# A change to a kernel

A Trainium2 kernel in raw Bass. Each change is traced through the code before it is run; then its result is given, and at the end why.

## The inputs

From the reference program:

~~~python
kernel_name = 'mk_metaformer_d1_conv_nchw256_r4_d8863b'
~~~

The reference program's inputs, by name, type and shape:

~~~text
x: float32 [16, 64, 56, 56]
L0_conv_weight: float32 [64, 64, 3, 3]
L0_conv_bias: float32 [64]
L0_ffn_W_gat: float32 [64, 16]
L0_ffn_att_src: float32 [4, 4]
L0_ffn_att_dst: float32 [4, 4]
L0_ffn_b_gat: float32 [16]
L0_ffn_ln_gamma: float32 [16]
L0_ffn_ln_beta: float32 [16]
L0_ffn_W1: float32 [4, 64, 128]
L0_ffn_b1: float32 [4, 128]
L0_ffn_W2: float32 [4, 128, 64]
L0_ffn_b2: float32 [4, 64]
L0_ffn_edge_index: int32 [2, 262144]
~~~

## The kernel

This version passes the check below. Parts that the changes do not touch are left out, as marked.

~~~python
from contextlib import ExitStack, contextmanager
import concourse.bass as bass
from concourse import mybir
F32 = mybir.dt.float32
BF16 = mybir.dt.bfloat16
F16 = mybir.dt.float16
I32 = mybir.dt.int32
U32 = mybir.dt.uint32
U16 = mybir.dt.uint16
ALU = mybir.AluOpType
ACT = mybir.ActivationFunctionType
AX = mybir.AxisListType
P = 128
B, CH, HGT, WID = 16, 64, 56, 56
# ... lines 15 to 20 left out
M = B * HGT * WID
# ... lines 22 to 29 left out
assert QCHUNKS * QGROUPS == GROUPS_P
# ... lines 31 to 36 left out
HEADS, DIM = 4, 4
FEAT = HEADS * DIM
ROW = FEAT + 2 * HEADS
VALS = FEAT + HEADS
BLK = 1024
BLK_BITS, LO_BITS = 10, 7
HI = BLK // P
NB = M // BLK
NQ = M // P
# ... lines 46 to 53 left out
U = 4
UNIT_RUN_BITS = 7
UG = 4
G = UG * U
BUFS = 4
UNROLL = 4
MAX_UNITS = (EDGES + SG * NB * (RUN - 1) + NB * (U * P - RUN)) // (U * P)
NG = -(-MAX_UNITS // UG)
TILES = NG * G
ID_W = -(-NG * UG // P)
PLACES = TILES // RUN
ALL_PLACES = PLACES + SG * RUN_COLS
assert 1 << RUN_BITS == RUN and 1 << UNIT_RUN_BITS == U * P // RUN == P
# ... lines 67 to 71 left out
class Signal:
    def __init__(self, sem):
        self.sem, self.base, self.k = sem, 0, 0
    @property
    def value(self):
        return self.base + self.k
def link(eng, instr, sig):
    instr.then_inc(sig.sem, 1)
    sig.k += 1
    eng.wait_ge(sig.sem, sig.value)
def hold(eng, sem, value, turns):
    eng.wait_ge(sem, value)
    eng.sem_inc(turns, 1)
@contextmanager
def rolled(eng, start, stop, sig, per_trip):
    first = sig.value
    with eng.Fori(start, stop) as i:
        sig.base, sig.k = (i - start) * per_trip + first, 0
        yield i
        assert sig.k == per_trip, sig.k
    sig.base, sig.k = first + (stop - start) * per_trip, 0
def build(nc, x, conv_w, conv_b, w_gat, att_src, att_dst, b_gat, ln_g, ln_b, w1, b1, w2, b2, edges, out):
    ctx = ExitStack()
    with ctx:
        def sb(name, shape, dt=F32):
            return ctx.enter_context(nc.sbuf_tensor(name, shape, dt))
        def sems(names):
            return {n: ctx.enter_context(nc.semaphore(n)) for n in names.split()}
        def dram(name, shape, dt=F32):
            return nc.dram_tensor(name, shape, dt).ap()
        xn_d = dram("xn_d", [P * FLAT_P])
        xq_d = dram("xq_d", [P * FLAT_P], BF16)
        x1_d = dram("x1_d", [B * CHUNKS, P, CHUNK])
# ... lines 105 to 110 stand in the diff
        ident = sb("ident", [P, P])
        ident_h = sb("ident_h", [P, P], BF16)
        ones = sb("ones", [P, P])
        below = sb("below", [P, P])
        halves = sb("halves", [P, P])
        lane = sb("lane", [P, P])
        unit_no = sb("unit_no", [P, ID_W])
        zero_row = sb("zero_row", [P, 512])
        eps_c = sb("eps_c", [P, 1])
        eps_t = sb("eps_t", [P, 1])
        scratch_i = sb("scratch_i", [P, P], I32)
        cbias = sb("cbias", [P, 1])
        proj = sb("proj", [P, 2, ROW])
        att = sb("att", [P, 2, FEAT])
        attw = sb("attw", [P, FEAT])
        vecs = sb("vecs", [P, 3, FEAT])
# ... lines 127 to 133 left out
        C = ctx.enter_context(nc.psum_tensor("C", [P, 4, 512], F32))
        with ExitStack() as ph:
            def tb(name, shape, dt=F32):
                return ph.enter_context(nc.sbuf_tensor(name, shape, dt))
# ... lines 138 to 141 left out
            src = tb("src", [P, ECOLS], I32)
            dst = tb("dst", [P, ECOLS], I32)
            X, D = [], []
            for t, edge_t in ((X, src), (D, dst)):
                t.append(tb(f"pixels{len(X)}{len(D)}", [P, CHUNKS, CHUNK])[:])
# ... lines 147 to 151 left out
            rows = tb("rows", [TOK, TOK_TILES, 2 * ROW])
            QN = QGROUPS * GROUP
            F = [X[k].rearrange("p c n -> p (c n)")[:, 0:QN].rearrange("p (g e) -> p g e", e=GROUP) for k in range(2)]
# ... lines 155 to 179 left out
            units_i = tb("units_i", [P, NB], I32)
# ... lines 181 to 186 left out
            place_i = tb("place_i", [P, RUN_COLS], I32)
            place_p = tb("place_p", [P, RUN_COLS], I32)
            slots = tb("slots", [P, 2, RUN_COLS], U32)
# ... lines 190 to 192 left out
            unit_blk_i = tb("unit_blk_i", [P, ID_W], I32)
# ... lines 194 to 211 left out
            node_img = node_d.rearrange("(b s j l) f -> b s l j f", b=B, s=2, l=TOK)
            WEIGHT_LOADS = 2 + 2 + 2 + 2 + 3 + 2 + 1 + 1 + 2
            @block.sync
            def _(sp):
# ... lines 216 to 218 left out
                for h in range(2):
# ... lines 220 to 222 left out
                    sp.dma_start(proj[a:a + CH, h, 0:FEAT], w_gat).then_inc(s["weights_loaded"], 16)
                    sp.dma_start(w1s[a:a + CH], w1.rearrange("e d f -> d e f")).then_inc(s["weights_loaded"], 16)
                for k, v in enumerate((b_gat, ln_g, ln_b)):
                    sp.dma_start(vecs[:, k, :], v.rearrange("(k f) -> k f", k=1).broadcast_to([P, FEAT])).then_inc(s["weights_loaded"], 16)
                for k, v in enumerate((att_src, att_dst)):
                    sp.dma_start(att[:, k, :], v.rearrange("(k h) d -> k (h d)", k=1).broadcast_to([P, FEAT])).then_inc(s["weights_loaded"], 16)
# ... lines 229 to 234 left out
                def load_x(b, k):
                    for h in range(2):
                        sp.dma_start(X[k][h * CH:(h + 1) * CH].rearrange("p c n -> p (c n)"), pixels(x, b, h)).then_inc(s[f"x_loaded{k}"], 16)
# ... lines 238 to 270 left out
                def load_c(b, k):
                    for h in range(2):
# ... lines 273 to 275 left out
                        sp.dma_start(X[k][h * CH:(h + 1) * CH].rearrange("p c n -> p (c n)"), pixels(x, b, h)).then_inc(s[f"c_loaded{k}"], 16)
                def store_rows(b):
                    hold(sp, s["rows_ready"], b + 1, s["sp_turns"])
                    for h in range(2):
                        sp.dma_start(node_img[b, h], rows[:, :, h * ROW:(h + 1) * ROW]).then_inc(s["rows_stored"], 16)
                def store_pair(i, more):
                    for k in range(2):
                        b = i * 2 + k
                        hold(sp, s["summed"], b + 1, s["sp_turns"])
                        sp.dma_start(x1_d[bass.ds(b * CHUNKS, CHUNKS)].rearrange("c p n -> p c n"), X[k]).then_inc(s[f"x1_stored{k}"], 16)
# ... lines 286 to 288 left out
                        sp.dma_start(t_d[bass.ds(b * CHUNKS, CHUNKS)].rearrange("c p n -> p c n"), D[k]).then_inc(s[f"t_stored{k}"], 16)
# ... lines 290 to 305 left out
            def _(pool):
                step = Signal(s["pstep"])
# ... lines 308 to 459 left out
            def _(act):
# ... lines 461 to 463 left out
                def group_out(i, k):
# ... lines 465 to 467 left out
                    act.copy(run_slots[:, k].rearrange("p c v -> p v c"),
                             C[:, k, 0:FIELDS * SLOT_COLS].rearrange("p (v c) -> p v c", v=FIELDS)).then_inc(s["group_out"], 1)
                def deviations(eps, k, ready):
                    act.activation(dev[:].rearrange("p j h -> p (j h)"), C[0:TOK, k, VAR_AT:VAR_AT + 2 * TOK_TILES], ACT.Sqrt, bias=eps[0:TOK]).then_inc(ready, 1)
# ... lines 472 to 483 left out
                def rows_out(b):
# ... lines 485 to 487 left out
                    act.copy(rows[:].rearrange("p (k j) f -> p k (j f)", k=2), C[0:TOK, 2:4, 0:14 * ROW]).then_inc(s["rows_ready"], 1)
# ... lines 489 to 505 left out
            def _(dve):
                step = Signal(s["vstep"])
                def L(instr):
                    link(dve, instr, step)
# ... lines 510 to 565 left out
                L(dve.tensor_scalar(before, local[:, :, 0:NB].rearrange("p g b -> p b g"), float(RUN), -1.0, ALU.mult, ALU.add))
                L(dve.tensor_tensor(banks(flat_before), banks(flat_before), A[:, :, 0:n], ALU.add))
                L(dve.tensor_copy(jump[:, :, 0:1], before[:, :, 0:1]))
                L(dve.tensor_tensor(jump[:, :, 1:SG], before[:, :, 1:SG], before[:, :, 0:SG - 1], ALU.subtract))
                L(dve.tensor_tensor(jump[:, :, 1:SG], jump[:, :, 1:SG], count[:, :, 0:SG - 1], ALU.subtract))
                L(dve.memset(pos[:], 0.0))
                def count_up(b):
                    dve.tensor_scalar(mask_h[:], blk_h[:], lane[:, bass.ds(b, 1)], None, ALU.is_equal)
                    L(dve.tensor_copy(inj[:].rearrange("p (g t) -> p g t", g=SG)[:, :, 0], jump[:, bass.ds(b, 1), :].rearrange("p k g -> p (k g)")))
                    L(dve.tensor_tensor_scan(run[:], mask_h[:], inj[:], 0.0, ALU.add, ALU.add))
                    dve.sem_inc(s["dve_turns"], 1)
                def take_places():
                    L(dve.copy_predicated(pos[:], mask_h[:].bitcast(U16), run[:]))
                def one_hot_step(i, k, j):
                    g = i * 2 + k
                    if not (isinstance(g, int) and g == 0):
                        dve.wait_ge(s["step_sums"], g * 2 + j - 1)
                    cols = bass.ds((g * 2 + j) * STEP, STEP)
                    def over(v, n):
                        return v.rearrange("p (k t) -> p k t", k=1).broadcast_to([P, n, STEP])
                    L(dve.tensor_tensor(hot_lo[:, j], lane_h[:], over(slot_lo[:, cols], P), ALU.is_equal))
                    L(dve.tensor_tensor(hot_col, lane_h[:, 0:SLOT_COLS, :], over(slot_col[:, cols], SLOT_COLS), ALU.is_equal))
                def spread_step(i, k, j):
                    dve.tensor_tensor(wide_rec[:, j], hot_col.rearrange("p (k c) t -> p k c t", k=1).broadcast_to([P, FIELDS, SLOT_COLS, STEP]),
                                      rec[:, bass.ds(i * 4 + k * 2 + j, 1), :, :].rearrange("p k v t -> p v k t").broadcast_to([P, FIELDS, SLOT_COLS, STEP]),
                                      ALU.mult).then_inc(s["spread_steps"], 1)
                def group_places(i, k):
                    here = bass.ds(i * 2 + k, 1)
                    L(dve.tensor_tensor(reached[:], local[:, here, :].broadcast_to([P, RUN_COLS, BLKS]),
                                        run_no[:].rearrange("p (c k) -> p c k", k=1).broadcast_to([P, RUN_COLS, BLKS]), ALU.is_le))
                    L(dve.tensor_tensor(reached[:], reached[:], delta[:, here, :].broadcast_to([P, RUN_COLS, BLKS]), ALU.mult))
                    L(dve.tensor_reduce(place[:], reached[:], AX.X, ALU.add))
                    L(dve.tensor_tensor(place_i[:], place[:], run_no[:], ALU.add))
                    L(dve.tensor_scalar(place_p[:], place_i[:], P - 1, None, ALU.bitwise_and))
                    L(dve.tensor_scalar(place_i[:], place_i[:], LO_BITS, None, ALU.arith_shift_right))
                    if not (isinstance(i, int) and i == 0):
                        dve.wait_ge(sent[k], i * (RUN_COLS * 16))
                    dve.scalar_tensor_tensor(out=slots[:, k, :].bitcast(I32), in0=place_p[:], scalar=float(ALL_PLACES), in1=place_i[:],
                                             op0=ALU.mult, op1=ALU.add).then_inc(s["group_slots"], 1)
                SORT_LINKS = 2 * 2 + 6
                def quantise(vals, whole, quant, n):
                    def wide(v):
                        return v.rearrange("p (n k) -> p n k", k=1).broadcast_to([P, n, GROUP])
                    L(dve.tensor_reduce(gmax[:, 0:n], vals, AX.X, ALU.max, apply_absolute_value=True))
                    L(dve.tensor_scalar(gmax[:, 0:n], gmax[:, 0:n], TINY, None, ALU.max))
                    L(dve.tensor_scalar(gscale[:, 0:n].bitcast(I32), gmax[:, 0:n].bitcast(I32), EXP_BITS, None, ALU.bitwise_and))
                    L(dve.tensor_scalar(ginv[:, 0:n].bitcast(I32), gscale[:, 0:n].bitcast(I32), -1.0, float(INV_BITS), ALU.mult, ALU.add))
                    L(dve.tensor_scalar(ginv[:, 0:n], ginv[:, 0:n], 128.0, None, ALU.mult))
                    L(dve.tensor_scalar(gscale[:, 0:n], gscale[:, 0:n], 1.0 / 128.0, None, ALU.mult))
                    L(dve.tensor_tensor(vals, vals, wide(ginv[:, 0:n]), ALU.mult))
                    L(dve.tensor_scalar(vals, vals, MAGIC, MAGIC + 127.0, ALU.add, ALU.min))
                    L(dve.tensor_scalar(whole, vals, MAGIC - 128.0, MAGIC, ALU.max, ALU.subtract))
                    return dve.tensor_tensor(quant, whole, wide(gscale[:, 0:n]), ALU.mult)
# ... lines 619 to 627 left out
                for h in range(2):
                    a = slice(h * CH, (h + 1) * CH)
                    for k in range(2):
                        L(dve.tensor_tensor(attw[a, :], proj[a, h, 0:FEAT], att[a, k, :], ALU.mult))
                        L(dve.tensor_reduce(proj[a, h, FEAT + k * HEADS:FEAT + (k + 1) * HEADS],
                                            attw[a, :].rearrange("p (h d) -> p h d", h=HEADS), AX.X, ALU.add))
                dve.engine_nop().then_inc(s["w_blocks"], 1)
                dve.wait_ge(s["w_turned"], 1)
                L(dve.tensor_copy(cw_t[:, 0:8].rearrange("p (b t) o -> p b (t o)", b=2), C[:].bitcast(BF16)[:, 0:2, 0:512]))
                dve.tensor_copy(cw_t[:, 8], C[:].bitcast(BF16)[:, 2, 0:P]).then_inc(s["w_ready"], 1)
                per_image = 3
                def scale(t, by, done):
                    flat, split = t.rearrange("p c n -> p (c n)"), 3 * 4 * TOK
                    L(dve.tensor_tensor(flat[:, 0:split].rearrange("p (k n) -> p k n", k=3), flat[:, 0:split].rearrange("p (k n) -> p k n", k=3),
                                        by[:, 0:3, 0:4 * TOK], ALU.mult))
                    dve.tensor_tensor(flat[:, split:HALF], flat[:, split:HALF], by[:, 3, 0:HALF - split], ALU.mult).then_inc(done, 1)
                def norm_pair(i):
                    for k in range(2):
                        b = i * 2 + k
                        dve.wait_ge(s["mean_ready"], b + 1)
                        if not (isinstance(i, int) and i == 0):
                            dve.wait_ge(s[f"xn_stored{k}"], i * 32)
                        dve.tensor_tensor(D[k], X[k], A[:, :, 0:CHUNK], ALU.subtract).then_inc(s["centred"], 1)
# ... lines 651 to 658 left out
                        scale(D[k], C, s["normed"])
                        take_places()
                norm_pair(0)
                with rolled(dve, 1, B // 2, step, 2 * (1 + per_image * 3)) as i:
# ... lines 663 to 668 left out
                L(dve.tensor_scalar(rest_i, slot_i, RUN_BITS, P - 1, ALU.arith_shift_right, ALU.bitwise_and))
                L(dve.tensor_copy(slot_lo, rest_i))
                L(dve.tensor_scalar(rest_i, slot_i, RUN_BITS + LO_BITS, None, ALU.arith_shift_right))
                L(dve.tensor_scalar(slot_i, slot_i, RUN - 1, None, ALU.bitwise_and))
                L(dve.scalar_tensor_tensor(out=slot_col, in0=rest_i, scalar=float(RUN), in1=slot_i, op0=ALU.mult, op1=ALU.add))
                def quantise_chunk(i, k):
                    dve.wait_ge(s[f"f_loaded{k}"], i * 16 + 16)
                    if not (isinstance(i, int) and i == 0):
# ... lines 677 to 686 left out
                with rolled(dve, 1, QCHUNKS // 2, step, 2 * (9 + SORT_LINKS)) as i:
# ... lines 688 to 690 left out
                def image_pair(i, last=False):
                    for k in range(2):
# ... lines 693 to 697 left out
                        dve.scalar_tensor_tensor(out=X[k], in0=A[:, :, 0:CHUNK], scalar=cbias[:], in1=X[k],
                                                 op0=ALU.add, op1=ALU.add).then_inc(s["summed"], 1)
# ... lines 700 to 702 left out
                        if not (isinstance(i, int) and i == 0):
                            dve.wait_ge(s[f"t_stored{k}"], i * 16)
                        dve.tensor_tensor(D[k], X[k], A[:, :, 0:CHUNK], ALU.subtract).then_inc(s["centred2"], 1)
# ... lines 706 to 713 left out
                        scale(D[k], A, s["tokens_ready"])
                image_pair(0)
                with rolled(dve, 1, B // 2 - 1, step, 2 * (1 + SORT_LINKS)) as i:
                    image_pair(i)
                image_pair(B // 2 - 1, True)
        with ExitStack() as ph:
            def tb(name, shape, dt=F32):
                return ph.enter_context(nc.sbuf_tensor(name, shape, dt))
            nodes = tb("nodes", [P, NQ, ROW])
            acc = tb("acc", [P, NQ, VALS])
# ... lines 724 to 730 stand in the diff
            amax_d = tb("amax_d", [HEADS, HEADS])
            na = tb("na", [P, NQ, HEADS])
            nb = tb("nb", [P, NQ, HEADS])
            lo_hot = tb("lo_hot", [P, UNROLL, G, P])
            hi_hot = tb("hi_hot", [P, UNROLL, G, HI])
# ... lines 736 to 757 stand in the diff
            mlp_stored = [ctx.enter_context(nc.semaphore(f"mlp_stored{h}")) for h in range(2)]
# ... lines 759 to 764 stand in the diff
            def bank_of(u):
                return 1 + u // 2, u % 2 * HI * VALS
            def unit_blocks(eng, g):
                return nc.values_load_multi_w_load_instructions(
                    blk_row[0:1, bass.ds(g * UG, UG)], engines=[eng.engine], min_val=0, max_val=NQ - HI,
                    skip_runtime_bounds_check_because="the blocks are clamped to the last one where they are made")[1]
            MLP_CHUNKS = B * CHUNKS
            MLP_TRIPS = MLP_CHUNKS * 2 // UNROLL
            TRIPS = -(-NG // UNROLL)
            LAST = NG - (TRIPS - 1) * UNROLL
            assert MLP_TRIPS < TRIPS and UG == 4 and LAST >= 3
            @block.sync
            def _(sp):
                sp.dma_start(srt[:].rearrange("p c k -> p (c k)"), edge_d.rearrange("(p n) e -> p (n e)", p=P)[:, 0:TILES * FIELDS]).then_inc(s["sorted_loaded"], 16)
                sp.dma_start(blk_row[:], blk_d.rearrange("(k n) -> k n", k=1)).then_inc(s["sorted_loaded"], 16)
# ... lines 780 to 785 stand in the diff
                    for h in range(2):
                        hold(sp, s[f"t_used{h}"], m, s["sp_turns2"])
                        sp.dma_start(T[h * CH:(h + 1) * CH], t_d[m, h * CH:(h + 1) * CH]).then_inc(s[f"t_loaded{h}"], 16)
                for k in range(NQ // GQ):
                    sp.wait_ge(s["gates_copied"], k + 1)
                    sp.dma_start(gate_d[k].rearrange("q e l -> (q e) l"), gate_rows[:, k % GATE_BUFS, :]).then_inc(gate_stored[k % GATE_BUFS], 16)
                for k in range(GATE_BUFS):
# ... lines 793 to 821 stand in the diff
                        act.wait_ge(s["picked_ready"], g * 2 - 1 + half)
# ... lines 823 to 831 stand in the diff
                    act.activation(hid[:], A[:, 2, 0:CHUNK], ACT.Gelu, bias=b1s[:, e:e + 1]).then_inc(s["gelu_ready"], 1)
                def pair_out(m, h, j):
                    if j == 0 and not (isinstance(m, int) and m == 0):
                        act.wait_ge(mlp_stored[h], m * 16)
                    act.wait_ge(s["pair_done"], (m * 2 + h) * 2 + j + 1)
                    act.activation(mlp[:, h, j, :], A[:, 3, 0:CHUNK], ACT.Identity, bias=b2s[:, j:j + 1]).then_inc(s["pair_out"], 1)
                    if j == 1:
                        act.wait_ge(s["pair_out"], (m * 2 + h) * 2 + 2)
                        act.sem_inc(s["act_turns2"], 1)
                        act.dma_start(mlp_d[m, h].rearrange("p j n -> p (j n)"), mlp[:, h].rearrange("p j n -> p (j n)")).then_inc(mlp_stored[h], 16)
                def stage_dst(g, k):
                    if not (isinstance(g, int) and g < 2):
                        act.wait_ge(s["picked_ready"], g * 2 - 2)
# ... lines 845 to 851 stand in the diff
                    left = LAST - 1 - k if last else UNROLL
                    if with_mlp:
                        gelu(m, h, 0)
                    if left >= 3:
                        stage_dst(g + 3, k + 3)
                    if with_mlp:
                        gelu(m, h, 1)
                        pair_out(m, h, 0)
                        gelu(m, h, 2)
                    if left >= 2:
# ... lines 862 to 882 stand in the diff
                    for k in range(UNROLL):
                        body(i, k, True)
                with act.Fori(MLP_TRIPS, TRIPS - 1) as i:
                    for k in range(UNROLL):
                        body(i, k, False)
                for k in range(LAST):
                    body(TRIPS - 1, k, False, True)
                for h in range(2):
                    act.wait_ge(mlp_stored[h], MLP_CHUNKS * 16)
                act.wait_ge(s["squares_ready"], 1)
                act.activation(acc[:, :, 0:FEAT], nodes[:, :, 0:FEAT], ACT.Square).then_inc(s["sqvar_ready"], 1)
                act.wait_ge(s["squares_ready"], 2)
                act.activation(na[:, :, 1], na[:, :, 0], ACT.Sqrt, bias=eps_t[:], scale=1.0 / FEAT).then_inc(s["sqrt_ready"], 1)
                act.wait_ge(s["exp_in"], 1)
                act.activation(nb[:], nb[:], ACT.Exp).then_inc(s["exp_ready"], 1)
            @block.tensor
            def _(pe):
                pe.wait_ge(s["amax_rows"], 1)
                pe.transpose(C[0:HEADS, 1, 0:P], amax[:], ident[:]).then_inc(s["amax_turned"], 1)
                pe.wait_ge(s["amax_diag"], 1)
                pe.matmul(A[:, 3, 0:HEADS], ones[0:HEADS, :], amax_d[:], start=True, stop=True).then_inc(s["amax_spread"], 1)
                def turn(g, k, half):
                    if half == 0:
                        pe.wait_ge(s["lo_hot_ready"], g + 1)
                    if not (isinstance(g, int) and g == 0 and half == 0):
                        pe.wait_ge(s["turned_copied"], g * 4 + half * 2)
                    for j in range(G // 2):
                        mm = pe.transpose(A[:, j // 4, (j % 4) * P:(j % 4 + 1) * P], lo_hot[:, k, half * G // 2 + j, :], ident[:])
                    mm.then_inc(s["turned"], 1)
                def pick_dst(g, k, half):
                    pe.wait_ge(s["turned_copied"], g * 4 + half * 2 + 2)
                    if half == 0 and not (isinstance(g, int) and g == 0):
                        pe.wait_ge(s["picked_read"], g)
                    pe.wait_ge(s["dst_rows_ready"], g * UG + (half + 1) * UG // 2)
                    for t in range(half * G // 2, (half + 1) * G // 2):
                        mm = pe.matmul(C[:, 0, t * HI * HEADS:(t + 1) * HI * HEADS], lo_hot_t[:, t, :],
                                       dst_rows[:, k % 2, t // U].rearrange("p h f -> p (h f)"), start=True, stop=True)
                    mm.then_inc(s["picked_ready"], 1)
                def scatter(g, k, units):
                    if units[0] == 0:
                        pe.wait_ge(s["spread_ready"], g + 1)
                    for u in units:
                        bank, at = bank_of(u)
                        for j in range(U):
                            mm = pe.matmul(C[:, bank, at:at + HI * VALS], lo_hot[:, k, u * U + j, :],
                                           spread[:, u * U + j].rearrange("p h v -> p (h v)"), start=(j == 0), stop=(j == U - 1))
                        if u % 2:
                            mm.then_inc(s["scattered"], 1)
                def up(m, h, e):
                    a = slice(h * CH, (h + 1) * CH)
                    if e == 0:
                        pe.wait_ge(s[f"t_loaded{h}"], m * 16 + 16)
                    pe.matmul(A[:, 2, 0:CHUNK], w1s[a, e, :], T[a, :], start=True, stop=True).then_inc(s["hidden"], 1)
                    if e == EXPERTS - 1:
                        pe.wait_ge(s["hidden"], (m * 2 + h) * EXPERTS + EXPERTS)
                        pe.sem_inc(s[f"t_used{h}"], 1)
                def down(m, h, e):
                    v = m * 2 + h
                    pe.wait_ge(s["gelu_ready"], v * EXPERTS + e + 1)
                    if e % 2 == 0 and not (isinstance(m, int) and m == 0 and h == 0 and e == 0):
# ... lines 943 to 947 left out
                def body(i, k, with_mlp, last=False):
                    g, k2 = i * UNROLL + k, (k + 2) % UNROLL
                    m, h = i * (UNROLL // 2) + k // 2, k % 2
# ... lines 951 to 960 left out
                    scatter(g, k, range(2, UG))
# ... lines 962 to 971 left out
                pe.wait_ge(s["sorted_loaded"], 32)
                pe.wait_ge(s["nodes_loaded"], 64)
# ... lines 974 to 977 left out
                for k in range(UNROLL):
                    body(0, k, True)
                with pe.Fori(1, MLP_TRIPS) as i:
                    for k in range(UNROLL):
                        body(i, k, True)
                with pe.Fori(MLP_TRIPS, TRIPS - 1) as i:
                    for k in range(UNROLL):
                        body(i, k, False)
                for k in range(LAST):
                    body(TRIPS - 1, k, False, True)
                for k in range(NQ // GQ):
                    if k == 0:
                        pe.wait_ge(s["gates_split"], 1)
                    if k >= 4:
                        pe.wait_ge(s["gates_copied"], k - 3)
                    pe.transpose(A[0:GQ * 3 * EXPERTS, k % 4, 0:P // 2].bitcast(BF16), parts[:, k * GQ:(k + 1) * GQ, :].rearrange("p q e -> p (q e)"), ident_h[:]).then_inc(s["gates_turned"], 1)
            @block.vector
            def _(dve):
                step = Signal(s["vstep2"])
# ... lines 997 to 1012 stand in the diff
                one_hots(1, 1)
                dve.wait_ge(s["nodes_loaded"], 64)
                a_src, a_dst = nodes[:, :, FEAT:FEAT + HEADS], nodes[:, :, FEAT + HEADS:ROW]
                dve.tensor_reduce(amax[:], a_src.rearrange("p q f -> p f q"), AX.X, ALU.max).then_inc(s["amax_rows"], 1)
                dve.wait_ge(s["amax_turned"], 1)
                L(dve.tensor_reduce(amax_t[:], C[0:HEADS, 1, 0:P], AX.X, ALU.max))
# ... lines 1019 to 1051 stand in the diff
                        bank, at = bank_of(u)
                        if u % 2 == 0:
# ... lines 1054 to 1081 stand in the diff
                    body(TRIPS - 1, k, True)
                agg, den = acc[:, :, 0:FEAT], acc[:, :, FEAT:VALS]
                L(dve.tensor_scalar(na[:], den, 1e-16, None, ALU.add))
                L(dve.reciprocal(nb[:], na[:]))
                dev = nodes[:, :, 0:FEAT]
                for h in range(HEADS):
                    L(dve.tensor_tensor(dev[:, :, h * DIM:(h + 1) * DIM], agg[:, :, h * DIM:(h + 1) * DIM],
                                        nb[:, :, h:h + 1].broadcast_to([P, NQ, DIM]), ALU.mult))
                L(dve.tensor_tensor(dev, dev, over_nodes(vecs[:, 0, :], FEAT), ALU.add))
                L(dve.tensor_reduce(na[:, :, 0], dev, AX.X, ALU.add))
                L(dve.tensor_scalar(na[:, :, 1], na[:, :, 0], 1.0 / FEAT, None, ALU.mult))
                dve.tensor_tensor(dev, dev, na[:, :, 1:2].broadcast_to([P, NQ, FEAT]), ALU.subtract).then_inc(s["squares_ready"], 1)
                scaled = lo_hot[:].rearrange("p b t l -> p (b t l)")[:, 0:NQ * FEAT].rearrange("p (q f) -> p q f", q=NQ)
                dve.wait_ge(s["squares_ready"], 1)
                L(dve.tensor_tensor(scaled, dev, over_nodes(vecs[:, 1, :], FEAT), ALU.mult))
                dve.wait_ge(s["sqvar_ready"], 1)
                dve.tensor_reduce(na[:, :, 0], agg, AX.X, ALU.add).then_inc(s["squares_ready"], 1)
                L(dve.tensor_reduce(nb[:], scaled.rearrange("p q (h d) -> p q d h", h=HEADS), AX.X, ALU.add))
                dve.wait_ge(s["sqrt_ready"], 1)
                L(dve.reciprocal(na[:, :, 2], na[:, :, 1]))
                L(dve.tensor_tensor(nb[:], nb[:], na[:, :, 2:3].broadcast_to([P, NQ, EXPERTS]), ALU.mult))
                L(dve.tensor_reduce(amax[:], vecs[:, 2, :].rearrange("p (h d) -> p d h", h=HEADS), AX.X, ALU.add))
                L(dve.tensor_tensor(nb[:], nb[:], over_nodes(amax[:], EXPERTS), ALU.add))
                L(dve.tensor_scalar(na[:], nb[:], 1.0 / HEADS, None, ALU.mult))
                rank, beat = acc[:, :, 0:EXPERTS], acc[:, :, EXPERTS]
                for e in range(EXPERTS):
                    L(dve.memset(rank[:, :, e], float(EXPERTS - 1 - e)))
                for e in range(EXPERTS):
                    for f in range(e + 1, EXPERTS):
                        L(dve.tensor_tensor(beat, na[:, :, e], na[:, :, f], ALU.is_ge))
                        L(dve.tensor_tensor(rank[:, :, e], rank[:, :, e], beat, ALU.subtract))
                        L(dve.tensor_tensor(rank[:, :, f], rank[:, :, f], beat, ALU.add))
                top, total = acc[:, :, EXPERTS], acc[:, :, EXPERTS + 1]
                L(dve.tensor_reduce(top, na[:], AX.X, ALU.max))
                dve.tensor_tensor(nb[:], na[:], acc[:, :, EXPERTS:EXPERTS + 1].broadcast_to([P, NQ, EXPERTS]), ALU.subtract).then_inc(s["exp_in"], 1)
                dve.wait_ge(s["exp_ready"], 1)
                L(dve.tensor_scalar(rank, rank, 1.5, None, ALU.is_lt))
                L(dve.tensor_tensor(nb[:], nb[:], rank, ALU.mult))
                L(dve.tensor_reduce(total, nb[:], AX.X, ALU.add))
                L(dve.reciprocal(top, total))
                L(dve.tensor_tensor(nb[:], nb[:], acc[:, :, EXPERTS:EXPERTS + 1].broadcast_to([P, NQ, EXPERTS]), ALU.mult))
                for r in range(3):
                    part = parts[:, :, r * EXPERTS:(r + 1) * EXPERTS]
                    if r < 2:
                        L(dve.tensor_copy(part, nb[:]))
                        L(dve.tensor_tensor(nb[:], nb[:], part, ALU.subtract))
                    else:
                        dve.tensor_copy(part, nb[:]).then_inc(s["gates_split"], 1)
                for k in range(NQ // GQ):
# ... lines 1131 to 1134 left out
        with ExitStack() as ph:
            def tb(name, shape, dt=F32):
                return ph.enter_context(nc.sbuf_tensor(name, shape, dt))
# ... lines 1138 to 1151 left out
            def _(sp):
# ... lines 1153 to 1155 left out
                def load_gates(pair, half):
                    sp.dma_start(gate_t[:, half], gate_d.rearrange("k q e l -> e (k q) l")[:, bass.ds(pair * PAIR_Q, PAIR_Q), :]).then_inc(s[f"gate_loaded{half}"], 16)
# ... lines 1158 to 1182 left out
            def _(pe):
# ... lines 1184 to 1192 left out
                def fold_pair(r, t, h, j, first):
# ... lines 1194 to 1197 left out
                    pe.matmul(C[h * CH:(h + 1) * CH, t % 2, 0:CHUNK], fold[:], gated[:, w % 4, :],
# ... lines 1199 to 1211 left out
            def _(dve):
                def add_x1(r, t):
                    dve.wait_ge(s["folded"], (r * STEPS + t + 1) * 4)
                    dve.tensor_tensor(X1[:, t % NBUF], X1[:, t % NBUF], C[:, t % 2, 0:CHUNK], ALU.add).then_inc(s["summed3"], 1)
                def round_of(r, first):
                    for t in range(STEPS):
                        dve.wait_ge(chunk_in[t % NBUF], (r * (STEPS // NBUF) + t // NBUF + 1) * 32)
                        for h in range(2):
                            for j in range(2):
# ... lines 1221 to 1224 left out
                                dve.tensor_tensor(gated[:, w % 4, :], mlp[:, t % NBUF, h, j, :], A[:, w % 4, 0:CHUNK], ALU.mult).then_inc(s["gated_ready"], 1)
# ... lines 1226 to 1247 left out
~~~

## The check

Each version is built for the chip and then run in the instruction-level simulator with its race detector on. The run must end, and the outputs must be finite and agree with the reference within bounds. A version can fail by a data race, a semaphore race, a deadlock, NaN or inf, wrong values, a read of memory that it has not written, or a refusal by the build. The simulator fills memory that was never written with NaN and refuses most reads of bytes that still belong to an earlier tile. The race detector takes semaphore waits and drains, with what follows from them, as order. Queue order serves between TensorE's matmuls and transposes, except in the row-tile case below; on another engine it does not order a compute instruction's write after an earlier compute instruction's read, whatever the distance. It also counts as data races, when nothing orders them, two engines on one PSUM bank and 32-partition quadrant, reads included; two matmuls from different row tiles of one tiling mode into one bank and quadrant; and two Pool instructions in which different Q7 cores both read or both write the same 16 partitions, the cores being counted from each operand's start partition. A wait on an engine's compute instruction covers its earlier compute instructions. Most reads of SBUF or PSUM bytes last written under another tensor's name are refused, padding included.

## Change 1, to the kernel above

~~~diff
--- before.py
+++ after.py
@@ -105,6 +105,7 @@
         t_d = dram("t_d", [B * CHUNKS, P, CHUNK])
         mlp_d = dram("mlp_d", [B * CHUNKS, 2, P, 2, CHUNK])
         node_d = dram("node_d", [M, ROW])
+        tab_d = dram("tab_d", [M, ROW])
         edge_d = dram("edge_d", [P * ALL_PLACES, RUN * FIELDS], F16)
         blk_d = dram("blk_d", [P * ID_W], I32)
         gate_d = dram("gate_d", [NQ // GQ, GQ, 3 * EXPERTS, P], BF16)
@@ -724,7 +725,8 @@
             srt = tb("srt", [P, TILES, FIELDS], F16)
             lo = srt[:, :, 2]
             hi = tb("hi", [P, TILES], BF16)
-            src_no = tb("src_no", [P, TILES], I32)
+            src_no = tb("src_no", [P, TILES], U32)
+            damp = tb("damp", [P, NQ, HEADS])
             blk_row = tb("blk_row", [1, P * ID_W], I32)
             amax = tb("amax", [P, HEADS])
             amax_t = tb("amax_t", [HEADS, 1])
@@ -736,22 +738,16 @@
             lo_hot_t = tb("lo_hot_t", [P, G, P])
             dst_rows = tb("dst_rows", [P, 2, UG, HI, HEADS])
             gath = tb("gath", [P, BUFS, G, ROW])
-            places = tb("places", [P, BUFS, G], U32)
             picked = tb("picked", [P, G, HEADS, HI])
-            adst = tb("adst", [P, G, HEADS])
-            shift = tb("shift", [P, G, HEADS])
-            logit = tb("logit", [P, G, HEADS])
-            weight = tb("weight", [P, G, HEADS])
-            vals = tb("vals", [P, G, VALS])
             spread = tb("spread", [P, G, HI, VALS])
             gate_rows = tb("gate_rows", [GQ * 3 * EXPERTS, GATE_BUFS, P], BF16)
             T = tb("T", [P, CHUNK])
             hid = tb("hid", [P, CHUNK])
             mlp = tb("mlp", [P, 2, 2, CHUNK])
             s = sems(
-                "nodes_loaded sorted_loaded src_ready vstep2 amax_rows amax_turned amax_diag amax_spread self_logits self_weights "
-                "lo_hot_ready dst_rows_ready turned turned_copied picked_ready picked_read logits_ready weights_ready rows_used "
-                "spread_ready scattered places_ready pool_turns2 sp_turns2 act_turns2 "
+                "nodes_loaded sorted_loaded src_ready vstep2 amax_rows amax_turned amax_diag amax_spread src_gaps dst_gaps damp_ready factors_ready "
+                "table_stored lo_hot_ready dst_rows_ready turned turned_copied picked_ready picked_read rows_used "
+                "spread_ready scattered sp_turns2 act_turns2 "
                 "t_loaded0 t_loaded1 t_used0 t_used1 hidden gelu_ready pair_done pair_out "
                 "squares_ready sqvar_ready sqrt_ready exp_in exp_ready gates_split gates_turned gates_copied"
             )
@@ -759,6 +755,11 @@
             gathered = [ctx.enter_context(nc.semaphore(f"gathered{k}")) for k in range(BUFS)]
             gate_stored = [ctx.enter_context(nc.semaphore(f"gate_stored{k}")) for k in range(GATE_BUFS)]
             block = ph.enter_context(nc.Block())
+            V = C[:, 3, :]
+            vals = V[:, 0:G * VALS].rearrange("p (t v) -> p t v", t=G)
+            dst_damp = V[:, G * VALS:G * (VALS + HEADS)].rearrange("p (t f) -> p t f", t=G)
+            lane_v = V[:, G * (VALS + HEADS):G * (VALS + HEADS) + P]
+            assert G * (VALS + HEADS) + P <= 512
             parts = nodes[:].rearrange("p q f -> p (q f)")[:, 0:NQ * 3 * EXPERTS // 2].bitcast(BF16).rearrange("p (q e) -> p q e", e=3 * EXPERTS)
             def over_nodes(v, n):
                 return v.rearrange("p (k f) -> p k f", k=1).broadcast_to([P, NQ, n])
@@ -780,6 +781,8 @@
                 for k in range(4):
                     n = NQ // 4
                     sp.dma_start(nodes[:, k * n:(k + 1) * n, :], node_d.rearrange("(q l) f -> l q f", l=P)[:, k * n:(k + 1) * n, :]).then_inc(s["nodes_loaded"], 16)
+                sp.wait_ge(s["factors_ready"], 2)
+                sp.dma_start(tab_d.rearrange("(l q) f -> l (q f)", l=P), nodes[:].rearrange("p q f -> p (q f)")).then_inc(s["table_stored"], 16)
                 for h in range(2):
                     sp.dma_start(T[h * CH:(h + 1) * CH], t_d[0, h * CH:(h + 1) * CH]).then_inc(s[f"t_loaded{h}"], 16)
                 with sp.Fori(1, MLP_CHUNKS) as m:
@@ -793,29 +796,22 @@
                     sp.wait_ge(gate_stored[k], 16 * len(range(k, NQ // GQ, GATE_BUFS)))
             @block.gpsimd
             def _(pool):
-                step = Signal(s["places_ready"])
                 pool.wait_ge(s["src_ready"], 1)
-                def gather(i, k, n):
-                    if not (isinstance(i, int) and i == 0):
-                        pool.wait_ge(s["rows_used"], (i - 1) * BUFS + k + n)
-                    link(pool, pool.tensor_copy(places[:, k:k + n, :].bitcast(I32).rearrange("p n t -> p (n t)"),
-                                                src_no[:, bass.ds((i * BUFS + k) * G, n * G)]), step)
-                    pool.sem_inc(s["pool_turns2"], 1)
-                    for b in range(k, k + n):
-                        for j in range(G):
-                            pool.indirect_dma_start(gath[:, b, j, :], None, node_d,
-                                                    bass.IndirectOffsetOnAxis(ap=places[:, b, j:j + 1], axis=0)).then_inc(gathered[b], 16)
-                for k in range(0, BUFS, 2):
-                    gather(0, k, 2)
-                with rolled(pool, 1, NG // BUFS, step, BUFS // 2) as i:
-                    for k in range(0, BUFS, 2):
-                        gather(i, k, 2)
-                for k in range(0, NG % BUFS, 2):
-                    gather(NG // BUFS, k, min(2, NG % BUFS - k))
+                pool.wait_ge(s["table_stored"], 16)
+                for g in range(NG):
+                    if g >= BUFS:
+                        pool.wait_ge(s["rows_used"], g - BUFS + 1)
+                    for j in range(G):
+                        t = g * G + j
+                        pool.indirect_dma_start(gath[:, g % BUFS, j, :], None, tab_d,
+                                                bass.IndirectOffsetOnAxis(ap=src_no[:, t:t + 1], axis=0)).then_inc(gathered[g % BUFS], 16)
             @block.scalar
             def _(act):
-                act.wait_ge(s["self_logits"], 1)
-                act.activation(nb[:], nb[:], ACT.Exp).then_inc(s["self_weights"], 1)
+                act.wait_ge(s["dst_gaps"], 1)
+                act.activation(damp[:], na[:], ACT.Exp).then_inc(s["damp_ready"], 1)
+                act.wait_ge(s["src_gaps"], 1)
+                act.activation(nodes[:, :, FEAT:FEAT + HEADS], nb[:], ACT.Exp, scale=0.2).then_inc(s["factors_ready"], 1)
+                act.activation(nodes[:, :, FEAT + HEADS:ROW], nb[:], ACT.Exp).then_inc(s["factors_ready"], 1)
                 def turned_copy(g, half):
                     act.wait_ge(s["turned"], g * 2 + half + 1)
                     if not (isinstance(g, int) and g == 0):
@@ -823,9 +819,6 @@
                     for c in range(2):
                         t = half * G // 2 + c * 4
                         act.copy(lo_hot_t[:, t:t + 4, :].rearrange("p t e -> p (t e)"), A[:, c, :]).then_inc(s["turned_copied"], 1)
-                def weigh(g):
-                    act.wait_ge(s["logits_ready"], g + 1)
-                    act.activation(weight[:], logit[:], ACT.Exp).then_inc(s["weights_ready"], 1)
                 def gelu(m, h, e):
                     v = (m * 2 + h) * EXPERTS + e
                     act.wait_ge(s["hidden"], v + 1)
@@ -845,7 +838,7 @@
                         act.sem_inc(s["act_turns2"], 1)
                     qs = unit_blocks(act, g)
                     for v in range(UG):
-                        act.copy(dst_rows[:, k % 2, v], nodes[:, bass.ds(qs[v], HI), FEAT + HEADS:ROW]).then_inc(s["dst_rows_ready"], 1)
+                        act.copy(dst_rows[:, k % 2, v], damp[:, bass.ds(qs[v], HI), :]).then_inc(s["dst_rows_ready"], 1)
                 def body(i, k, with_mlp, last=False):
                     g = i * UNROLL + k
                     m, h = i * (UNROLL // 2) + k // 2, k % 2
@@ -862,21 +855,18 @@
                         turned_copy(g + 2, 0)
                     if with_mlp:
                         gelu(m, h, 3)
-                    if left >= 1:
-                        weigh(g + 1)
                     if left >= 2:
                         turned_copy(g + 2, 1)
                     if with_mlp:
                         pair_out(m, h, 1)
                 act.wait_ge(s["sorted_loaded"], 32)
-                act.wait_ge(s["nodes_loaded"], 64)
+                act.wait_ge(s["damp_ready"], 1)
                 for k in range(2):
                     stage_dst(k, k)
                 for g in range(2):
                     for half in range(2):
                         turned_copy(g, half)
                 stage_dst(2, 2)
-                weigh(0)
                 for k in range(UNROLL):
                     body(0, k, True)
                 with act.Fori(1, MLP_TRIPS) as i:
@@ -997,16 +987,19 @@
                 def L(instr):
                     link(dve, instr, step)
                 dve.wait_ge(s["sorted_loaded"], 32)
+                L(dve.tensor_copy(lane_v, lane[:]))
                 mixed_i = spread[:].rearrange("p t h v -> p (t h v)").bitcast(I32)[:, 0:TILES]
+                row_i = lo_hot[:].rearrange("p b t l -> p (b t l)").bitcast(I32)[:, 0:TILES]
                 L(dve.tensor_copy(mixed_i, srt[:, :, 1]))
-                L(dve.tensor_scalar(src_no[:], mixed_i, P - 1, None, ALU.bitwise_and))
-                dve.scalar_tensor_tensor(out=src_no[:], in0=srt[:, :, 0], scalar=float(P), in1=src_no[:], op0=ALU.mult, op1=ALU.add).then_inc(s["src_ready"], 1)
+                L(dve.tensor_scalar(row_i, mixed_i, P - 1, None, ALU.bitwise_and))
+                dve.scalar_tensor_tensor(out=src_no[:].bitcast(I32), in0=row_i, scalar=float(NQ), in1=srt[:, :, 0], op0=ALU.mult, op1=ALU.add).then_inc(s["src_ready"], 1)
+                dve.wait_ge(s["src_ready"], 1)
                 L(dve.tensor_scalar(mixed_i, mixed_i, LO_BITS, None, ALU.arith_shift_right))
                 L(dve.tensor_copy(hi[:], mixed_i))
                 def one_hots(g, k):
-                    L(dve.tensor_tensor(hi_hot[:, k], lane[:, 1:HI + 1].rearrange("p (k h) -> p k h", k=1).broadcast_to([P, G, HI]),
+                    L(dve.tensor_tensor(hi_hot[:, k], lane_v[:, 1:HI + 1].rearrange("p (k h) -> p k h", k=1).broadcast_to([P, G, HI]),
                                         hi[:, bass.ds(g * G, G)].rearrange("p (t k) -> p t k", k=1).broadcast_to([P, G, HI]), ALU.is_equal))
-                    dve.tensor_tensor(lo_hot[:, k], lane[:].rearrange("p (k h) -> p k h", k=1).broadcast_to([P, G, P]),
+                    dve.tensor_tensor(lo_hot[:, k], lane_v.rearrange("p (k h) -> p k h", k=1).broadcast_to([P, G, P]),
                                       lo[:, bass.ds(g * G, G)].rearrange("p (t k) -> p t k", k=1).broadcast_to([P, G, P]),
                                       ALU.is_equal).then_inc(s["lo_hot_ready"], 1)
                 one_hots(0, 0)
@@ -1019,33 +1012,39 @@
                 dve.tensor_scalar(amax_d[:], ident[0:HEADS, 0:HEADS], amax_t[:], None, ALU.mult).then_inc(s["amax_diag"], 1)
                 dve.wait_ge(s["amax_spread"], 1)
                 L(dve.tensor_copy(amax[:], A[:, 3, 0:HEADS]))
-                def leaky(out_t, v):
-                    return dve.scalar_tensor_tensor(out=out_t, in0=v, scalar=0.2, in1=v, op0=ALU.mult, op1=ALU.max)
                 L(dve.tensor_tensor(na[:], a_dst, over_nodes(amax[:], HEADS), ALU.add))
-                L(leaky(na[:], na[:]))
-                L(dve.tensor_tensor(nb[:], a_src, a_dst, ALU.add))
-                L(leaky(nb[:], nb[:]))
-                dve.tensor_tensor(nb[:], nb[:], na[:], ALU.subtract).then_inc(s["self_logits"], 1)
-                dve.wait_ge(s["self_weights"], 1)
+                dve.tensor_scalar(na[:], na[:], 0.0, -0.8, ALU.max, ALU.mult).then_inc(s["dst_gaps"], 1)
+                dve.tensor_tensor(nb[:], a_src, over_nodes(amax[:], HEADS), ALU.subtract).then_inc(s["src_gaps"], 1)
+                dve.wait_ge(s["damp_ready"], 1)
+                dve.wait_ge(s["factors_ready"], 2)
+                slow, fast = nodes[:, :, FEAT:FEAT + HEADS], nodes[:, :, FEAT + HEADS:ROW]
+                L(dve.tensor_tensor(nb[:], slow, damp[:], ALU.mult))
+                L(dve.tensor_tensor(nb[:], nb[:], fast, ALU.max))
                 L(dve.tensor_copy(acc[:, :, FEAT:VALS], nb[:]))
                 for h in range(HEADS):
                     L(dve.tensor_tensor(acc[:, :, h * DIM:(h + 1) * DIM], nodes[:, :, h * DIM:(h + 1) * DIM],
                                         nb[:, :, h:h + 1].broadcast_to([P, NQ, DIM]), ALU.mult))
-                def per_edge(v):
-                    return v.rearrange("p (k f) -> p k f", k=1).broadcast_to([P, G, HEADS])
-                def logits(g, i, k):
+                def pick_damp(g, k):
                     dve.wait_ge(s["picked_ready"], g * 2 + 2)
                     dve.tensor_tensor(picked[:], C[:, 0, 0:G * HI * HEADS].rearrange("p (t h f) -> p t f h", t=G, h=HI),
                                       hi_hot[:, k].rearrange("p t (k h) -> p t k h", k=1).broadcast_to([P, G, HEADS, HI]),
                                       ALU.mult).then_inc(s["picked_read"], 1)
                     dve.wait_ge(s["picked_read"], g + 1)
-                    L(dve.tensor_reduce(adst[:], picked[:], AX.X, ALU.add))
-                    L(dve.tensor_tensor(shift[:], adst[:], per_edge(amax[:]), ALU.add))
-                    L(leaky(shift[:], shift[:]))
+                    L(dve.tensor_reduce(dst_damp, picked[:], AX.X, ALU.add))
+                def weigh(g, i, k):
+                    weight = vals[:, :, FEAT:VALS]
                     dve.wait_ge(gathered[k % BUFS], (i * (UNROLL // BUFS) + k // BUFS + 1) * (G * 16))
-                    L(dve.tensor_tensor(adst[:], adst[:], gath[:, k % BUFS, :, FEAT:FEAT + HEADS], ALU.add))
-                    L(leaky(adst[:], adst[:]))
-                    dve.tensor_tensor(logit[:], adst[:], shift[:], ALU.subtract).then_inc(s["logits_ready"], 1)
+                    L(dve.tensor_tensor(weight, gath[:, k % BUFS, :, FEAT:FEAT + HEADS], dst_damp, ALU.mult))
+                    L(dve.tensor_tensor(weight, gath[:, k % BUFS, :, FEAT + HEADS:ROW], weight, ALU.max))
+                    dve.tensor_tensor(vals[:, :, 0:FEAT].rearrange("p t (h d) -> p t h d", h=HEADS),
+                                      gath[:, k % BUFS, :, 0:FEAT].rearrange("p t (h d) -> p t h d", h=HEADS),
+                                      weight.rearrange("p t (h k) -> p t h k", k=1).broadcast_to([P, G, HEADS, DIM]),
+                                      ALU.mult).then_inc(s["rows_used"], 1)
+                def spread_out(g, k):
+                    dve.wait_ge(s["rows_used"], g + 1)
+                    dve.tensor_tensor(spread[:], hi_hot[:, k].rearrange("p t (h k) -> p t h k", k=1).broadcast_to([P, G, HI, VALS]),
+                                      vals.rearrange("p t (k v) -> p t k v", k=1).broadcast_to([P, G, HI, VALS]),
+                                      ALU.mult).then_inc(s["spread_ready"], 1)
                 def add_up(g):
                     qs = unit_blocks(dve, g)
                     for u in range(UG):
@@ -1054,28 +1053,21 @@
                             dve.wait_ge(s["scattered"], g * 2 + bank)
                         here = acc[:, bass.ds(qs[u], HI), :]
                         L(dve.tensor_tensor(here, here, C[:, bank, at:at + HI * VALS].rearrange("p (h v) -> p h v", h=HI), ALU.add))
-                def spread_out(g, k):
-                    dve.wait_ge(s["weights_ready"], g + 1)
-                    L(dve.tensor_copy(vals[:, :, FEAT:VALS], weight[:]))
-                    h4 = vals[:, :, 0:FEAT].rearrange("p t (h d) -> p t h d", h=HEADS)
-                    dve.tensor_tensor(h4, gath[:, k % BUFS, :, 0:FEAT].rearrange("p t (h d) -> p t h d", h=HEADS),
-                                      weight[:].rearrange("p t (h k) -> p t h k", k=1).broadcast_to([P, G, HEADS, DIM]),
-                                      ALU.mult).then_inc(s["rows_used"], 1)
-                    dve.wait_ge(s["rows_used"], g + 1)
-                    dve.tensor_tensor(spread[:], hi_hot[:, k].rearrange("p t (h k) -> p t h k", k=1).broadcast_to([P, G, HI, VALS]),
-                                      vals[:].rearrange("p t (k v) -> p t k v", k=1).broadcast_to([P, G, HI, VALS]),
-                                      ALU.mult).then_inc(s["spread_ready"], 1)
                 def body(i, k, last=False):
                     g = i * UNROLL + k
                     left = LAST - 1 - k if last else UNROLL
-                    spread_out(g, k)
                     if left >= 2:
                         one_hots(g + 2, (k + 2) % UNROLL)
                     if left >= 1:
-                        logits(g + 1, i + (k + 1) // UNROLL, (k + 1) % UNROLL)
+                        pick_damp(g + 1, (k + 1) % UNROLL)
                     add_up(g)
-                logits(0, 0, 0)
-                with rolled(dve, 0, TRIPS - 1, step, UNROLL * (5 + UG + 2)) as i:
+                    if left >= 1:
+                        weigh(g + 1, i + (k + 1) // UNROLL, (k + 1) % UNROLL)
+                        spread_out(g + 1, (k + 1) % UNROLL)
+                pick_damp(0, 0)
+                weigh(0, 0, 0)
+                spread_out(0, 0)
+                with rolled(dve, 0, TRIPS - 1, step, UNROLL * (4 + UG)) as i:
                     for k in range(UNROLL):
                         body(i, k)
                 for k in range(LAST):
~~~

### Trace

**1. Hunks in order.**
- DRAM `tab_d [M, ROW]` is new.
- `src_no` becomes U32. `damp [P,NQ,HEADS]` is new. `places, adst, shift, logit, weight, vals` go.
- The semaphore list loses `self_logits self_weights logits_ready weights_ready places_ready pool_turns2` and gains `src_gaps dst_gaps damp_ready factors_ready table_stored`.
- `V = C[:,3,:]` holds `vals` (320 words), `dst_damp` (64) and `lane_v` (128).
- SP stores `nodes` to `tab_d`.
- Pool becomes an unrolled gather from `tab_d`, with offsets straight from `src_no`.
- ACT gains three Exp instructions writing `damp` and `nodes[:,:,16:24]`. `weigh` leaves ACT, and `dst_rows` copies from `damp`.
- DVE gets a new row number, `row_i` in `lo_hot`, one-hots from `lane_v`, new start-up factors, new `pick_damp`/`weigh`/`spread_out`, a new body order and a new per-trip count.

**2. Bank C3.** Sizes: G=16, VALS=20, HEADS=4, so 320+64+128=512, exactly one bank. Does another engine touch it? In this phase the printed PE writes to C are `C[0:HEADS,1]`, `C[:,0]` and `C[:,bank]`, with `bank_of(u)` = 1,1,2,2. The ACT code printed here reads only A. So bank 3 belongs to DVE alone, and earlier phases stand in an earlier block.

Operand legality: the Trainium skill's PSUM page says a VectorE instruction given two PSUM tensors reads the second as zeros, and that writes need a 4-byte dtype. Each instruction that reads the bank is checked:
- `weight = gath * dst_damp` has one PSUM input.
- `max(gath, weight)` has one.
- `gath * weight` has one.
- `hi_hot * vals` has one.
- `lane_v == hi` and `lane_v == lo` have one each.

All outputs there are F32. Pool's offsets stay in SBUF. Legal.

**3. Row number.** Before: `srt0*P + (mixed & 127)`, which is q*128+l. Now it is `row_i*NQ + srt0` = l*392+q. The table is written as `"(l q) f -> l (q f)"` from `nodes[l,q,:]`, whose load was `"(q l) f -> l q f"`. Row l*392+q therefore holds node q*128+l. The maximum is 127*392+391=50175, below M=50176 and below 2^24, so exact in fp32.

`row_i` lives in `lo_hot` (8192 words), while `mixed_i` already fits TILES into 2560 words. Does `one_hots(0,0)` overwrite `row_i` while it is being read? `dve.wait_ge(s["src_ready"], 1)` stands between them, and it also covers the in-place shift of `mixed_i`.

**4. Arithmetic.** Let M0=amax, c=a_dst+M0 and s=a_src. The old weight was exp(lrelu(s+a_dst) − lrelu(c)).
- If c≥0, the two branches are exp(s−M0) and exp(0.2(s−M0)−0.8c). These are `fast` and `slow*damp`, with damp=exp(−0.8c).
- If c<0, then s+a_dst≤c<0, so the result is exp(0.2(s−M0)). Here damp=exp(0)=1, and `slow`≥`fast` because s≤M0.

The max picks the right one both times. `tensor_scalar(na, 0.0, -0.8, max, mult)` gives max first. No exponent is positive, so nothing overflows. Padding edges match no lane in 1..8, so `hi_hot` is 0. Their damp is 0, their weight is finite, and their spread is 0.

**5. Start-up order.**
- DVE links the `na` add, then increments `dst_gaps`. ACT waits for it and reads `na`.
- DVE's `nb` subtraction increments `src_gaps`. ACT waits before overwriting `nodes[:,:,16:24]`. That wait also covers DVE's earlier reads of `a_src` and `a_dst`, and DVE's `nodes_loaded` wait.
- SP waits `factors_ready` 2, so both halves are written, then stores. Pool waits `table_stored` 16 and `src_ready` 1.
- DVE waits `damp_ready` and `factors_ready` 2 before it reads `slow`, `fast`, `damp` and rewrites `nb`.
- `stage_dst` reads `damp` after `act.wait_ge(s["damp_ready"], 1)`. `blk_row` is covered by `sorted_loaded`.

Is there a cycle? ACT now waits for `dst_gaps`, which needs `amax_turned` and `amax_spread` from PE. PE runs those first, with no wait on ACT. SP's T loads now sit behind `factors_ready`, which depends on nothing from T. No cycle.

The later `dev` writes into `nodes` could meet SP's table read. Table_stored → Pool → gathered → DVE orders them.

The amax read of `A[:,3]` comes before PE's `down` through ACT. `dst_gaps` follows that copy, and `gelu` follows ACT's wait on it, so the order once given by `self_logits` remains.

**6. Loop, DVE against PE.** Old order: spread g, one_hots g+2, pick g+1, add_up g, spread g+1. New: prologue spread 0, then body g = one_hots g+2, pick g+1, add_up g, weigh g+1, spread g+1. The sequence PE sees is the same. In body 0, PE's scatter(0) needs `spread_ready` 1, which the prologue gives. `add_up(0)` waits `scattered` 1 and 2. In body 5, spread 6 follows `scattered` 12. In the last trip k=LAST−1 has left=0, so only `add_up` runs, and its spread came from k=LAST−2. PE's body is partly left out, but its order against DVE's increments has not changed.

**7. Write after read on DVE.** Queue order does not help here.
- `vals` is read by spread_out(g) and rewritten by weigh(g+1). Between them, `add_up(g)` waits `scattered`, which PE raises only after `spread_ready` g+1.
- `spread` takes the same path and also needs scatter(g) finished. Satisfied.
- `hi_hot`/`lo_hot` slot (g+2)%4 was last used by group g−2, and `scattered` for that group was waited in add_up(g−2).
- `dst_damp` is written by a linked reduce. Its read in weigh is linked before the next pick.
- The feature product reads `weight` after a link. spread_out waits `rows_used` g+1 before reading the features.
- PSUM banks 1 and 2 are rewritten by scatter(g+1) after `spread_ready` g+2, which follows the linked adds of g.

**8. Gather counts.** Group 4 reuses buffer 0 when `rows_used` ≥ 1, and group g when it is ≥ g−3. Per buffer 16 DMAs of 16 give 256. Weigh for g+1 in trip i waits (i+(k+1)//4+1)*256. For g+1=4 that is 512, which is right. The next round on a buffer starts only after DVE passed the full count, so no mixed increments arise. `src_no` is written once.

**9. Link count.** Per body: one_hots 1, pick_damp 1, weigh 2, add_up 4, spread_out 0. That is 8 = 4+UG, matching `UNROLL * (4 + UG)`.

**10. Removed waits.** ACT's `weigh` goes together with DVE's `weights_ready` and `logits_ready`. ACT's remaining waits are explicit: `turned`, `picked_ready`, `hidden` and `pair_done`. For group 5, stage_dst waits `picked_ready` 8, so group 3, the last user of that `dst_rows` half, is done. Nothing rests on the removed edges.

**11. Space.** Added: `damp` 392*4*4=6272 B. Removed: 256+4*256+1280=2560 B. Net +3712 B. Printed buffers plus an estimate of TILES near 2300 come to about 200 KiB, against about 208 KiB usable. Constants behind TILES and several persistent tensors are left out, so the total cannot be formed. Some risk stays open.

**12. Weighing.** No printed line fails. The riskiest new access is DVE rewriting `vals` in C bank 3 while spread_out's read is unretired; `dve.wait_ge(s["scattered"], g * 2 + bank)` closes it. Space, and a numeric shift near the gate ranks, are the remaining doubts. The forecast is a pass.

Verdict before the run: it passes the check (chance of passing: 83 in 100).

### Result

The version passed the check. It also gave the right result on a Trainium2 chip.

## Why change 1 passed

A near version failed with a data race:

~~~text
PsumBankConflict: PSUM bank conflict (core 0): PE WRITE(C) and the earlier DVE READ(C) both use PSUM bank 5, partitions 0-31, and nothing orders them: the earlier instruction is DVE instruction #1236 and engine PE is only synchronized with DVE instructions through #1234.
Prior Instruction I-13629 : DVE TensorTensor out=[dt.float32@acc_set:R[DVE_tmp_13634][[7840, 128], [1, 160]]] in=[dt.float32@acc_set:R[DVE_tmp_13634][[7840, 128], [1, 160]], dt.float32@C_set+672:[[2048, 128], [1, 160]]] op=AluOpType.add  update:S[vstep2]++1
[cut]
~~~

From that version to this one (the hunks that bear on the fault; 4 others are left out):

~~~diff
--- before.py
+++ after.py
@@ -1061,7 +1061,8 @@
                     if left >= 1:
                         pick_damp(g + 1, (k + 1) % UNROLL)
+                    add_up(g)
+                    if left >= 1:
                         weigh(g + 1, i + (k + 1) // UNROLL, (k + 1) % UNROLL)
                         spread_out(g + 1, (k + 1) % UNROLL)
-                    add_up(g)
                 pick_damp(0, 0)
                 weigh(0, 0, 0)
~~~

The riskiest place is the hand-over of the scatter banks. PE's `scatter(g + 1)` overwrites C banks 1 and 2 after `pe.wait_ge(s["spread_ready"], g + 1)`, called with g+1, so it needs `spread_ready` at g+2. This version calls `add_up(g)` before `spread_out(g + 1, (k + 1) % UNROLL)`. Each add is an `L(...)` that DVE waits on, so that increment follows all four reads.

The near version called `spread_out(g + 1, ...)` first. PE could then start group g+1 while DVE still read group g. The message fits: the prior instruction adds `C_set+672`, which is 512+160, that is C bank 1 at offset `HI * VALS` = 160, the u=1 half. It updates `vstep2` and is #1236, while PE was ordered only through #1234. The PE instruction is not printed; it is likely a scatter matmul of the next group. A second `spread` buffer would protect only the SBUF operand, not these banks; whether the near version had one is not shown in the printed hunk.

The new order also makes one `spread` buffer enough: `dve.wait_ge(s["scattered"], g * 2 + bank)` in `add_up(g)` shows group g's matmuls finished before it is rewritten. The deciding rule, one bank and 32-partition quadrant for one engine at a time, stands in the check and the message; the Trainium skill's PSUM page states it for the chip.

The trace in hindsight. The forecast was right. Step 7 decided it: banks 1 and 2 are rewritten "after `spread_ready` g+2, which follows the linked adds of g". Step 12 ranked `vals` as the riskiest access instead; the near run exposed the scatter banks, which step 7 had closed in one line. Step 10 is false in its list: "remaining waits are explicit: `turned`, `picked_ready`, `hidden` and `pair_done`" leaves out `mlp_stored[h]` and `pair_out`, both waited in `pair_out(m, h, j)`. Step 4's padding claim rests on left-out lines, and step 11's total near 200 KiB is a guess. Step 6 relies on PE's body, which is partly left out. The result settles the space doubt and the doubt about values near gate ranks, for the inputs run, in the simulator and on the chip.

To carry over. When a loop is reordered so that a producer's signal moves relative to a consumer's PSUM reads, check that the signal releasing the next matmuls into those banks comes after the reads complete; a second SBUF operand buffer does not protect the banks.
